# A change to a kernel

A Trainium2 kernel in raw Bass. Each change is traced through the code before it is run; then its result is given, and at the end why.

## The inputs

The reference program's inputs, by name, type and shape:

~~~text
r_dense_x: float32 [512, 128]
ids: int32 [512, 26]
tbl_0: float32 [1250, 128]
tbl_1: float32 [12500, 128]
tbl_2: float32 [1250, 128]
tbl_3: float32 [1000, 128]
tbl_4: float32 [1250, 128]
tbl_5: float32 [1250, 128]
tbl_6: float32 [125000, 128]
tbl_7: float32 [12500, 128]
tbl_8: float32 [1250, 128]
tbl_9: float32 [1000, 128]
tbl_10: float32 [1000, 128]
tbl_11: float32 [1250, 128]
tbl_12: float32 [1000, 128]
tbl_13: float32 [12500, 128]
tbl_14: float32 [12500, 128]
tbl_15: float32 [12500, 128]
tbl_16: float32 [12500, 128]
tbl_17: float32 [1250, 128]
tbl_18: float32 [12500, 128]
tbl_19: float32 [12500, 128]
tbl_20: float32 [1250, 128]
tbl_21: float32 [1250, 128]
tbl_22: float32 [1000, 128]
tbl_23: float32 [1250, 128]
tbl_24: float32 [1250, 128]
tbl_25: float32 [1000, 128]
W_top1: float32 [479, 512]
b_top1: float32 [512]
W_top2: float32 [512, 256]
b_top2: float32 [256]
W_top3: float32 [256, 1]
~~~

## The kernel

This version passes the check below. Lines that stand in the diff are not repeated here, as marked.

~~~python
from contextlib import ExitStack
import concourse.bass as bass
from concourse import mybir
F32 = mybir.dt.float32
F32R = mybir.dt.float32r
I32 = mybir.dt.int32
ALU = mybir.AluOpType
ACT = mybir.ActivationFunctionType
P = 128
TILES = 4
BATCH = TILES * P
FIELDS = 26
SLOTS = FIELDS + 1
# ... lines 14 to 21 stand in the diff
NE = len(EARLY_FIELDS)
NL = len(LATE_FIELDS)
NO = len(ONEHOT_FIELDS)
# ... lines 25 to 41 stand in the diff
H2 = 256
N1 = H1 // P
# ... lines 44 to 57 stand in the diff
        box = [(f0, g0)]
        for step_g, step_f, count in dims:
            box = [(f + n * step_f, g + n * step_g) for f, g in box for n in range(count)]
        order += box
    return order
# ... lines 63 to 97 stand in the diff
        pairs = sb("pairs", [P, PAIR_CHUNKS * P])
# ... lines 99 to 197 stand in the diff
        @block.gpsimd
        def _(pool):
            nc.gpsimd.memset(ident[:], 0.0).then_inc(blank, 1)
            pool.wait_ge(blank, 1)
            nc.gpsimd.affine_select(out=ident[:], in_=ident[:], compare_op=ALU.not_equal, fill=1.0, base=0,
                                    pattern=[[-1, P]], channel_multiplier=1).then_inc(consts_ready, 1)
# ... lines 204 to 313 stand in the diff
                            v = vecs[:, j * JQ + b * QB + q, :]
# ... lines 315 to 390 stand in the diff
                    src = bass.AP(tensor=dots[:].tensor, offset=g * 32 + f,
                                  ap=[[SLOTS * 32, P]] + [[32 * step_g + step_f, count]
                                                          for step_g, step_f, count in dims])
                    names = "abc"[:len(dims)]
                    dst = pairs[:, at:at + n]
                    if len(dims) > 1:
# ... lines 397 to 510 stand in the diff
    from concourse.bass_utils import run_bass_kernel_spmd
    row_of = {}
    for i in range(SLOTS):
        for j in range(i + 1, SLOTS):
            row_of[i, j] = len(row_of)
    order = [row_of[tuple(sorted((SLOT_FIELDS[f], SLOT_FIELDS[g])))] for f, g in pack_order()]
    w1_in = np.asarray(inputs["W_top1"])
    w1 = np.zeros(((PAIR_CHUNKS + 1) * P, H1), w1_in.dtype)
# ... lines 519 to 536 stand in the diff
    for name, a in arrays.items():
        given[f"{name}_dram"] = np.ascontiguousarray(a)
# ... lines 539 to 545 stand in the diff
~~~

## The check

Each version is built for the chip and then run in the instruction-level simulator with its race detector on. The run must end, and the outputs must be finite and agree with the reference within bounds. A version can fail by a data race, a semaphore race, a deadlock, NaN or inf, wrong values, a read of memory that it has not written, or a refusal by the build. The simulator fills memory that was never written with NaN and refuses most reads of bytes that still belong to an earlier tile.

## Change 1, to the kernel above

~~~diff
--- before.py
+++ after.py
@@ -14,8 +14,8 @@
 D = 128
 VOCAB = [1250, 12500, 1250, 1000, 1250, 1250, 125000, 12500, 1250, 1000, 1000, 1250, 1000,
          12500, 12500, 12500, 12500, 1250, 12500, 12500, 1250, 1250, 1000, 1250, 1250, 1000]
-EARLY_FIELDS = [3, 9, 10, 12, 22]
-LATE_FIELDS = [25, 0, 2, 4]
+EARLY_FIELDS = [3, 9, 10, 12, 22, 25]
+LATE_FIELDS = [0, 2, 4, 5, 8, 11]
 ONEHOT_FIELDS = EARLY_FIELDS + LATE_FIELDS
 GATHER_FIELDS = [f for f in range(FIELDS) if f not in ONEHOT_FIELDS]
 SLOT_FIELDS = EARLY_FIELDS + [FIELDS] + LATE_FIELDS + GATHER_FIELDS
@@ -25,17 +25,21 @@
 NG = len(GATHER_FIELDS)
 DENSE = NE
 KNOWN = NO + 1
-ROWS = 125
-CHUNKS = [VOCAB[f] // ROWS for f in ONEHOT_FIELDS]
-CHUNK0 = [sum(CHUNKS[:i]) for i in range(NO)]
+COUPLES = NO // 2
+EARLY_COUPLES = NE // 2
+CHUNKS = [-(-VOCAB[ONEHOT_FIELDS[2 * c]] // 125) for c in range(COUPLES)]
+CHUNK0 = [sum(CHUNKS[:c]) for c in range(COUPLES + 1)]
 MAX_CHUNKS = max(CHUNKS)
-HELD = 4
-MADE = 3
-GROUP_SIZES = [4, 4, 4, 3, 2]
-GROUPS = [range(sum(GROUP_SIZES[:i]), sum(GROUP_SIZES[:i + 1])) for i in range(len(GROUP_SIZES))]
+assert all(VOCAB[f] <= P * CHUNKS[i // 2] for i, f in enumerate(ONEHOT_FIELDS))
+HELD = 5
+WIDE = 3
+RING = 7
+AHEAD = 3
+FIRST_GROUPS = [range(0, 4), range(4, 6)]
+GROUPS = [range(0, 4), range(4, 8), range(8, 12), range(12, 14)]
 NGROUPS = len(GROUPS)
-HALF_GROUPS = [range(2), range(2, NGROUPS)]
-HALVES = [slice(0, GROUPS[1].stop), slice(GROUPS[1].stop, NG)]
+NFIRST = len(FIRST_GROUPS)
+assert FIRST_GROUPS[-1].stop == NL and GROUPS[-1].stop == NG
 JQ = P // 4
 QB = JQ // 2
 H1 = 512
@@ -44,14 +48,15 @@
 N2 = H2 // P
 N1_DVE = N1 - 1
 PACKS = [
+    (16, 0, [(1, 0, 8), (0, 1, 16)]),
+    (8, 0, [(1, 0, 8), (0, 1, 8)]),
+    (24, 0, [(1, 0, 3), (0, 1, 24)]),
+    (4, 0, [(8, 8, 3), (1, 0, 4), (0, 1, 4)]),
+    (2, 0, [(4, 4, 6), (1, 0, 2), (0, 1, 2)]),
     (1, 0, [(2, 2, 13)]),
-    (2, 0, [(4, 4, 6), (1, 0, 2), (0, 1, 2)]),
     (26, 24, [(0, 1, 2)]),
-    (4, 0, [(8, 8, 3), (1, 0, 4), (0, 1, 4)]),
-    (8, 0, [(1, 0, 8), (0, 1, 8)]),
-    (24, 16, [(1, 0, 3), (0, 1, 8)]),
-    (16, 0, [(1, 0, 11), (0, 1, 16)]),
 ]
+PACKED_AFTER = {0: 0, 2: 1, 6: 2}
 def pack_order():
     order = []
     for g0, f0, dims in PACKS:
@@ -63,35 +68,26 @@
 PAIRS = SLOTS * (SLOTS - 1) // 2
 assert sorted(pack_order()) == [(f, g) for f in range(SLOTS) for g in range(f + 1, SLOTS)]
 PAIR_CHUNKS = -(-PAIRS // P)
-LATE_AFTER = {"gram": [NE], "pairs": [NE + 1], "layer1": [NE + 2, NE + 3]}
-MAKE_BEFORE = {"dots": [NE, NE + 1], "pairs_t": [NE + 2], "h1": [NE + 3]}
-TURN_AFTER = {1: ["late"], 2: [0, 1], 3: [2], 4: [3, 4]}
-WX_AFTER, W1_AFTER, W2_AFTER = HELD, NE + 1, NE + 3
-RELOAD_AFTER = {NE + 1: 0, NE + 2: 1}
-START_GROUPS = [4]
-KEEP_CLOCK = 4
-NEXT_AFTER = {"gram": [0], "pairs": [1], "layer1": [2, 3]}
 def slot(i):
     return i if i < NE else i + 1
-def build(nc, ids_gather, ids_late_in, ids_onehot, x, tables, w1, b1, w2, b2, w3, out):
+def build(nc, ids_gather, ids_onehot, xt, tabs, tables, w1, w2, small, out):
     with ExitStack() as ctx:
         def sb(name, shape, dt=F32):
             return ctx.enter_context(nc.sbuf_tensor(name, shape, dt))
         def sem(name):
             return ctx.enter_context(nc.semaphore(name))
         ident = sb("ident", [P, P])
-        zeros = sb("zeros", [P, P])
+        pick = sb("pick", [NO, NO], F32R)
         row_ids = sb("row_ids", [P, 2, MAX_CHUNKS])
-        ids_now = sb("ids_now", [P, NG], I32)
-        ids_late = sb("ids_late", [P, NL], I32)
-        ids_wide = sb("ids_wide", [P, HELD, BATCH], I32)
+        ids_rows = sb("ids_rows", [P, NL + TILES * NG], I32)
+        ids_in = sb("ids_in", [NO, BATCH], I32)
+        ids_flat = sb("ids_flat", [NO, BATCH], F32R)
+        ids_wide = sb("ids_wide", [P, WIDE, 2, BATCH])
         table = sb("table", [P, HELD, MAX_CHUNKS, D])
-        high = sb("high", [P, HELD, MAX_CHUNKS, D], F32R)
-        low = sb("low", [P, MADE, MAX_CHUNKS, D], F32R)
-        onehot = sb("onehot", [P, MADE, MAX_CHUNKS, BATCH], F32R)
-        rows = sb("rows", [P, NG, D])
-        rows_late = sb("rows_late", [P, NL, D])
-        x_rows = sb("x_rows", [P, TILES, D])
+        high = sb("high", [P, 2, 2, MAX_CHUNKS, D], F32R)
+        low = sb("low", [P, 2, 2, MAX_CHUNKS, D], F32R)
+        onehot = sb("onehot", [P, RING, 2, BATCH], F32R)
+        rows = sb("rows", [P, NL + TILES * NG, D])
         known = sb("known", [P, KNOWN, BATCH])
         vecs = sb("vecs", [P, P, SLOTS])
         dots = sb("dots", [P, SLOTS, 32])
@@ -99,99 +95,80 @@
         pairs_t = sb("pairs_t", [P, PAIR_CHUNKS, P])
         w1_sb = sb("w1_sb", [P, PAIR_CHUNKS + 1, H1])
         w2_sb = sb("w2_sb", [P, N1, H2])
-        w3_sb = sb("w3_sb", [P, N2])
-        b1_sb = sb("b1_sb", [P, N1])
-        b2_sb = sb("b2_sb", [P, N2])
+        small_sb = sb("small_sb", [P, N1 + 2 * N2])
         h1 = sb("h1", [P, N1, P])
         h2 = sb("h2", [P, N2, P])
         y = sb("y", [1, BATCH])
+        b1_sb = small_sb[:, 0:N1]
+        b2_sb = small_sb[:, N1:N1 + N2]
+        w3_sb = small_sb[:, N1 + N2:]
         turn_ps = ctx.enter_context(nc.psum_tensor("turn_ps", [P, 2, 512], F32))
         look_ps = ctx.enter_context(nc.psum_tensor("look_ps", [P, 2, 512], F32))
         gram_ps = ctx.enter_context(nc.psum_tensor("gram_ps", [P, 2, 512], F32))
         mlp_ps = ctx.enter_context(nc.psum_tensor("mlp_ps", [P, 2, 512], F32))
-        ids_landed = [sem("ids_landed_a"), sem("ids_landed_b")]
-        ids_late_landed = sem("ids_late_landed")
-        wide_landed = [sem(f"wide_landed{i}") for i in range(NO)]
+        ids_first_landed, ids_rest_landed, ids_in_landed = sem("ids_first_landed"), sem("ids_rest_landed"), sem("ids_in_landed")
         x_landed = sem("x_landed")
         table_landed = [sem(f"table_landed{i}") for i in range(NO)]
         wx_landed, w1_landed, w2_landed, small_landed = sem("wx_landed"), sem("w1_landed"), sem("w2_landed"), sem("small_landed")
-        rows_landed = [sem(f"rows_landed{g}") for g in range(NGROUPS)]
-        rows_late_landed = sem("rows_late_landed")
-        group_begun = sem("group_begun")
+        first_landed = [sem(f"first_landed{u}") for u in range(NFIRST)]
+        rows_landed = [sem(f"rows_landed{u}") for u in range(NGROUPS)]
         blank = sem("blank")
         consts_ready = sem("consts_ready")
-        zeros_ready = sem("zeros_ready")
+        pick_ready = sem("pick_ready")
+        flat_ready = sem("flat_ready")
+        wide_made = sem("wide_made")
+        wide_ready = sem("wide_ready")
         high_ready = sem("high_ready")
         low_ready = sem("low_ready")
         onehot_ready = sem("onehot_ready")
+        chunk_done = sem("chunk_done")
+        look_saved = sem("look_saved")
         turned = sem("turned")
         turn_saved = sem("turn_saved")
-        looked = sem("looked")
-        look_saved = sem("look_saved")
         known_placed = sem("known_placed")
         gram_done = sem("gram_done")
         dots_ready = sem("dots_ready")
         pairs_packed = sem("pairs_packed")
         pairs_turned = sem("pairs_turned")
-        pairs_saved = [sem("pairs_saved_dve"), sem("pairs_saved_act")]
+        pairs_saved = [sem(f"pairs_saved{c}") for c in range(PAIR_CHUNKS)]
         h1_done = sem("h1_done")
         h1_saved = [sem("h1_saved_dve"), sem("h1_saved_act")]
         h2_done = sem("h2_done")
-        h2_saved = [sem("h2_saved_dve"), sem("h2_saved_act")]
+        h2_saved = [sem(f"h2_saved{m}") for m in range(N2)]
         y_done = sem("y_done")
         y_saved = sem("y_saved")
         out_landed = sem("out_landed")
-        ids_tiles = ids_gather.rearrange("(t p) f -> t p f", p=P)
         h_cols = [slice(n * P, (n + 1) * P) for n in range(4)]
-        def samples(i):
-            return slice(0 if i < NE else P, BATCH)
+        def samples(c):
+            return slice(0 if c < EARLY_COUPLES else P, BATCH)
+        def look_banks(c):
+            return look_ps if c % 2 == 0 else mlp_ps
+        def high_of(i):
+            return high[:, (i // 2) % 2, i % 2, 0:CHUNKS[i // 2], :]
+        def low_of(i):
+            return low[:, (i // 2) % 2, i % 2, 0:CHUNKS[i // 2], :]
         def table_of(i):
-            return table[0:ROWS, i % HELD, 0:CHUNKS[i], :]
-        def high_of(i):
-            return high[0:ROWS, i % HELD, 0:CHUNKS[i], :]
-        def low_of(i):
-            return low[0:ROWS, i % MADE, 0:CHUNKS[i], :]
+            return table[:, i % HELD, 0:CHUNKS[i // 2], :]
         def table_dma(eng, i):
-            eng.dma_start(table_of(i), tables[ONEHOT_FIELDS[i]].rearrange("(p k) d -> p k d", p=ROWS)
-                          ).then_inc(table_landed[i], 16)
-        def wide_dma(eng, i):
-            eng.dma_start(ids_wide[:, i % HELD, :],
-                          ids_onehot[i * BATCH:(i + 1) * BATCH].rearrange("(o n) -> o n", o=1)
-                          .to_broadcast([P, BATCH])).then_inc(wide_landed[i], 16)
+            eng.dma_start(table_of(i).rearrange("p k d -> p (k d)"), tabs[i]).then_inc(table_landed[i], 16)
         block = ctx.enter_context(nc.Block())
         @block.sync
         def _(sp):
-            def reload_ids(t, h):
-                for g in HALF_GROUPS[h]:
-                    sp.wait_ge(rows_landed[g], t * (16 * len(GROUPS[g])) + 16 * len(GROUPS[g]))
-                sp.dma_start(ids_now[:, HALVES[h]], ids_tiles[t + 1, :, HALVES[h]]).then_inc(ids_landed[h], 16)
-            sp.dma_start(ids_late[:], ids_late_in).then_inc(ids_late_landed, 16)
+            sp.dma_start(ids_rows[:, 0:NL + NG], ids_gather[:, 0:NL + NG]).then_inc(ids_first_landed, 16)
             table_dma(sp, 0)
-            for h in range(2):
-                sp.dma_start(ids_now[:, HALVES[h]], ids_tiles[0, :, HALVES[h]]).then_inc(ids_landed[h], 16)
-            for i in range(1, HELD):
-                wide_dma(sp, i)
-                table_dma(sp, i)
-            sp.dma_start(b1_sb[:], b1).then_inc(small_landed, 16)
-            sp.dma_start(b2_sb[:], b2).then_inc(small_landed, 16)
-            sp.dma_start(w3_sb[:], w3).then_inc(small_landed, 16)
+            sp.dma_start(ids_rows[:, NL + NG:], ids_gather[:, NL + NG:]).then_inc(ids_rest_landed, 16)
+            table_dma(sp, 2)
+            table_dma(sp, 3)
+            table_dma(sp, 4)
+            sp.dma_start(known[:, DENSE, :], xt).then_inc(x_landed, 16)
             for i in range(HELD, NO):
-                sp.wait_ge(onehot_ready, CHUNK0[i - HELD + 1])
-                wide_dma(sp, i)
                 sp.wait_ge(low_ready, i - HELD + 1)
                 table_dma(sp, i)
-                if i in RELOAD_AFTER:
-                    reload_ids(0, RELOAD_AFTER[i])
-                if i == WX_AFTER:
-                    sp.dma_start(w1_sb[:, PAIR_CHUNKS, :], w1[:, PAIR_CHUNKS * H1:]).then_inc(wx_landed, 16)
-                if i == W1_AFTER:
-                    sp.dma_start(w1_sb[:, 0:PAIR_CHUNKS, :].rearrange("p c n -> p (c n)"), w1[:, 0:PAIR_CHUNKS * H1]
-                                 ).then_inc(w1_landed, 16)
-                if i == W2_AFTER:
-                    sp.dma_start(w2_sb[:], w2.rearrange("(n p) m -> p n m", p=P)).then_inc(w2_landed, 16)
-            with sp.Fori(1, TILES - 1) as t:
-                for h in range(2):
-                    reload_ids(t, h)
+            sp.dma_start(small_sb[:], small).then_inc(small_landed, 16)
+            sp.dma_start(w1_sb[:, PAIR_CHUNKS, :], w1[:, PAIR_CHUNKS * H1:]).then_inc(wx_landed, 16)
+            sp.dma_start(w1_sb[:, 0:PAIR_CHUNKS, :].rearrange("p c n -> p (c n)"), w1[:, 0:PAIR_CHUNKS * H1]
+                         ).then_inc(w1_landed, 16)
+            sp.dma_start(w2_sb[:].rearrange("p n m -> p (n m)"), w2).then_inc(w2_landed, 16)
             sp.wait_ge(y_saved, TILES)
             sp.dma_start(out.rearrange("b o -> o b"), y[:]).then_inc(out_landed, 16)
             sp.wait_ge(out_landed, 16)
@@ -204,110 +181,76 @@
             for i, n in enumerate((8, 10)):
                 nc.gpsimd.iota(row_ids[:, i, 0:n], pattern=[[1, n]], base=0, channel_multiplier=n,
                                allow_small_or_imprecise_dtypes=True).then_inc(consts_ready, 1)
-            def gather_tile(t, first):
-                for h in range(2):
-                    pool.wait_ge(ids_landed[h], t * 16 + 16)
-                    for g in HALF_GROUPS[h]:
-                        if not first:
-                            pool.wait_ge(turned, t * NGROUPS + (g + 3 - NGROUPS))
-                            pool.sem_inc(group_begun, 1)
-                        for i in GROUPS[g]:
-                            nc.gpsimd.indirect_dma_start(
-                                rows[:, i, :], None, tables[GATHER_FIELDS[i]],
-                                bass.IndirectOffsetOnAxis(ap=ids_now[:, i:i + 1], axis=0)
-                            ).then_inc(rows_landed[g], 16)
-            pool.wait_ge(ids_late_landed, 16)
-            for i in range(NL):
-                nc.gpsimd.indirect_dma_start(
-                    rows_late[:, i, :], None, tables[LATE_FIELDS[i]],
-                    bass.IndirectOffsetOnAxis(ap=ids_late[:, i:i + 1], axis=0)).then_inc(rows_late_landed, 16)
-            gather_tile(0, True)
-            with pool.Fori(1, TILES) as t:
-                gather_tile(t, False)
+            def gather(field, at, landed):
+                nc.gpsimd.indirect_dma_start(rows[:, at, :], None, tables[field],
+                                             bass.IndirectOffsetOnAxis(ap=ids_rows[:, at:at + 1], axis=0)
+                                             ).then_inc(landed, 16)
+            pool.wait_ge(ids_first_landed, 16)
+            for u in range(NFIRST):
+                for i in FIRST_GROUPS[u]:
+                    gather(LATE_FIELDS[i], i, first_landed[u])
+            for t in range(TILES):
+                if t == 1:
+                    pool.wait_ge(ids_rest_landed, 16)
+                for u in range(NGROUPS):
+                    if t > 0:
+                        pool.wait_ge(rows_landed[u], t * 16 * len(GROUPS[u]))
+                    for i in GROUPS[u]:
+                        gather(GATHER_FIELDS[i], NL + t * NG + i, rows_landed[u])
         @block.tensor
         def _(pe):
-            def look_up(i):
-                if i >= 2:
-                    pe.wait_ge(look_saved, i - 1)
-                pe.wait_ge(high_ready, i + 1)
-                products = [(part[:, k, :], k) for part in (high_of(i), low_of(i)) for k in range(CHUNKS[i])]
-                for n, (rows_of_table, k) in enumerate(products):
-                    if n < CHUNKS[i]:
-                        pe.wait_ge(onehot_ready, CHUNK0[i] + k + 1)
-                    elif n == CHUNKS[i]:
-                        pe.wait_ge(low_ready, i + 1)
-                    mm = nc.tensor.matmul(look_ps[:, i % 2, samples(i)], rows_of_table,
-                                          onehot[0:ROWS, i % MADE, k, samples(i)],
-                                          start=(n == 0), stop=(n == len(products) - 1))
-                mm.then_inc(looked, 1)
-            def turn_group(t, u):
-                pe.wait_ge(turn_saved, t * NGROUPS + (u + 1))
+            def widen(c):
+                if c >= 1:
+                    pe.wait_ge(wide_ready, c)
+                for f in range(2):
+                    mm = nc.tensor.matmul(gram_ps[:, f, :], pick[:, 2 * c + f:2 * c + f + 1].to_broadcast([NO, P]),
+                                          ids_flat[:], start=True, stop=True)
+                mm.then_inc(wide_made, 1)
+            def product(c, f, k, part, start, stop):
+                return nc.tensor.matmul(look_banks(c)[:, f, samples(c)], part(2 * c + f)[:, k, :],
+                                        onehot[:, (CHUNK0[c] + k) % RING, f, samples(c)], start=start, stop=stop)
+            def look_up(c):
+                n = CHUNKS[c]
+                if c >= 2:
+                    pe.wait_ge(look_saved, c - 1)
+                for k in range(AHEAD):
+                    pe.wait_ge(onehot_ready, CHUNK0[c] + k + 1)
+                    for f in range(2):
+                        pe.wait_ge(high_ready, 2 * c + f + 1)
+                        product(c, f, k, high_of, k == 0, False)
+                for k in range(n):
+                    if k + AHEAD < n:
+                        pe.wait_ge(onehot_ready, CHUNK0[c] + k + AHEAD + 1)
+                        for f in range(2):
+                            product(c, f, k + AHEAD, high_of, False, False)
+                    for f in range(2):
+                        pe.wait_ge(low_ready, 2 * c + f + 1)
+                        mm = product(c, f, k, low_of, False, k == n - 1)
+                    mm.then_inc(chunk_done, 1)
+            def turn_first(u):
+                if u >= 2:
+                    pe.wait_ge(turn_saved, u - 1)
+                pe.wait_ge(first_landed[u], 16 * len(FIRST_GROUPS[u]))
+                for n, i in enumerate(FIRST_GROUPS[u]):
+                    mm = nc.tensor.transpose(turn_ps[:, u % 2, n * P:(n + 1) * P], rows[:, i, :], ident[:])
+                mm.then_inc(turned, 1)
+            def turn(t, u):
+                pe.wait_ge(turn_saved, t * NGROUPS + (NFIRST + u - 1))
                 pe.wait_ge(rows_landed[u], t * (16 * len(GROUPS[u])) + 16 * len(GROUPS[u]))
                 for n, i in enumerate(GROUPS[u]):
-                    mm = nc.tensor.transpose(turn_ps[:, u % 2, n * P:(n + 1) * P], rows[:, i, :], ident[:])
+                    mm = nc.tensor.transpose(turn_ps[:, (NFIRST + u) % 2, n * P:(n + 1) * P],
+                                             rows_at(t, i), ident[:])
                 mm.then_inc(turned, 1)
-            pe.wait_ge(zeros_ready, 1)
-            for b in range(2):
-                for q in range(0, QB, 4):
-                    nc.tensor.matmul(gram_ps[:, b, q * SLOTS:(q + 4) * SLOTS], zeros[:], zeros[:, 0:4 * SLOTS],
-                                     start=True, stop=True)
-            pe.wait_ge(consts_ready, 3)
-            pe.wait_ge(x_landed, 16)
-            for i in range(TILES):
-                mm = nc.tensor.transpose(turn_ps[:, 0, i * P:(i + 1) * P], x_rows[:, i, :], ident[:])
-            mm.then_inc(turned, 1)
-            for i in range(NE):
-                look_up(i)
-                for u in TURN_AFTER.get(i, []):
-                    if u == "late":
-                        pe.wait_ge(rows_late_landed, 16 * NL)
-                        for n in range(NL):
-                            mm = nc.tensor.transpose(turn_ps[:, 1, n * P:(n + 1) * P], rows_late[:, n, :], ident[:])
-                        mm.then_inc(turned, 1)
-                    else:
-                        turn_group(0, u)
-            def between(t, step, first, last):
-                if not last:
-                    for u in NEXT_AFTER[step]:
-                        turn_group(t + 1, u)
-                if first:
-                    for i in LATE_AFTER.get(step, []):
-                        look_up(i)
-            def layer2(done):
-                for m in range(N2):
-                    for n in range(N1):
-                        if m == 0:
-                            if n < N1_DVE:
-                                pe.wait_ge(h1_saved[0], done * N1_DVE + (n + 1 - N1_DVE))
-                            else:
-                                pe.wait_ge(h1_saved[1], done)
-                        mm = nc.tensor.matmul(look_ps[:, m, 0:P], w2_sb[:, n, m * P:(m + 1) * P],
-                                              h1[:, n, :], start=(n == 0), stop=(n == N1 - 1))
-                    mm.then_inc(h2_done, 1)
-            def layer3(done):
-                for m in range(N2):
-                    pe.wait_ge(h2_saved[m], done)
-                    mm = nc.tensor.matmul(look_ps[0:1, 0, P:2 * P], w3_sb[:, m:m + 1], h2[:, m, :],
-                                          start=(m == 0), stop=(m == N2 - 1))
-                mm.then_inc(y_done, 1)
-            def tile(t, first, last):
-                if not first:
-                    for u in START_GROUPS[:-1]:
-                        turn_group(t, u)
-                if not first:
-                    pe.wait_ge(h1_saved[0], t * N1_DVE)
-                    pe.wait_ge(h1_saved[1], t)
+            def rows_at(t, i):
+                return rows[:, NL + t * NG + i, :]
+            def dense(t):
                 for n in range(N1):
                     nc.tensor.matmul(mlp_ps[:, n // N1_DVE, h_cols[n % N1_DVE]], w1_sb[:, PAIR_CHUNKS, n * P:(n + 1) * P],
                                      known[:, DENSE, bass.ts(t, P)], start=(n % N1_DVE == 0), stop=False,
                                      skip_group_check=True)
-                if last:
-                    for _ in range(KEEP_CLOCK):
-                        nc.tensor.matmul(look_ps[:, 0, 2 * P:3 * P], zeros[:], zeros[:], start=True, stop=True)
-                if not first:
-                    turn_group(t, START_GROUPS[-1])
+            def gram(t):
                 pe.wait_ge(known_placed, t + 1)
-                pe.wait_ge(turn_saved, t * NGROUPS + NGROUPS + 2)
+                pe.wait_ge(turn_saved, t * NGROUPS + (NFIRST + NGROUPS))
                 for b in range(2):
                     for q in range(QB):
                         for j in range(4):
@@ -315,76 +258,108 @@
                             mm = nc.tensor.matmul(gram_ps[32 * j:32 * j + SLOTS, b, q * SLOTS:(q + 1) * SLOTS],
                                                   v, v, start=True, stop=True)
                 mm.then_inc(gram_done, 1)
-                if not first:
-                    layer2(t)
-                between(t, "gram", first, last)
-                pe.wait_ge(pairs_packed, t + 1)
+            def turn_pairs(t):
                 for c in range(PAIR_CHUNKS):
-                    mm = nc.tensor.transpose(gram_ps[:, c // 2, (c % 2) * P:(c % 2 + 1) * P],
-                                             pairs[:, c * P:(c + 1) * P], ident[:])
-                    if c in (1, PAIR_CHUNKS - 1):
-                        mm.then_inc(pairs_turned, 1)
-                between(t, "pairs", first, last)
-                if not first:
-                    layer3(t)
-                if first:
-                    pe.wait_ge(w1_landed, 16)
-                for n in range(N1):
-                    for c in range(PAIR_CHUNKS):
-                        if n == 0 and c % 2 == 0:
-                            pe.wait_ge(pairs_saved[c // 2], t + 1)
+                    pe.wait_ge(pairs_packed, t * PAIR_CHUNKS + (c + 1))
+                    nc.tensor.transpose(gram_ps[:, c // 2, (c % 2) * P:(c % 2 + 1) * P],
+                                        pairs[:, c * P:(c + 1) * P], ident[:]).then_inc(pairs_turned, 1)
+            def layer1(t):
+                for c in range(PAIR_CHUNKS):
+                    pe.wait_ge(pairs_saved[c], t + 1)
+                    for n in range(N1):
                         mm = nc.tensor.matmul(mlp_ps[:, n // N1_DVE, h_cols[n % N1_DVE]], w1_sb[:, c, n * P:(n + 1) * P],
                                               pairs_t[:, c, :], start=False, stop=(c == PAIR_CHUNKS - 1),
                                               skip_group_check=True)
-                    if n >= N1_DVE - 1:
-                        mm.then_inc(h1_done, 1)
-                between(t, "layer1", first, last)
+                        if c == PAIR_CHUNKS - 1:
+                            mm.then_inc(h1_done, 1)
+            def layer2(t):
+                for n in range(N1):
+                    if n < N1_DVE:
+                        pe.wait_ge(h1_saved[0], t * N1_DVE + (n + 1))
+                    else:
+                        pe.wait_ge(h1_saved[1], t + 1)
+                    for m in range(N2):
+                        mm = nc.tensor.matmul(look_ps[:, m, 0:P], w2_sb[:, n, m * P:(m + 1) * P],
+                                              h1[:, n, :], start=(n == 0), stop=(n == N1 - 1))
+                        if n == N1 - 1:
+                            mm.then_inc(h2_done, 1)
+            def layer3(t):
+                for m in range(N2):
+                    pe.wait_ge(h2_saved[m], t + 1)
+                    mm = nc.tensor.matmul(look_ps[0:1, 0, P:2 * P], w3_sb[:, m:m + 1], h2[:, m, :],
+                                          start=(m == 0), stop=(m == N2 - 1))
+                mm.then_inc(y_done, 1)
+            pe.wait_ge(pick_ready, 1)
+            pe.wait_ge(flat_ready, 1)
+            widen(0)
+            widen(1)
+            look_up(0)
+            widen(2)
+            turn_first(0)
+            look_up(1)
+            widen(3)
+            turn_first(1)
+            turn(0, 0)
+            look_up(2)
+            widen(4)
+            turn(0, 1)
+            look_up(3)
+            widen(5)
+            turn(0, 2)
+            turn(0, 3)
+            gram(0)
+            look_up(4)
+            look_up(5)
+            pe.wait_ge(look_saved, COUPLES)
+            pe.wait_ge(x_landed, 16)
             pe.wait_ge(wx_landed, 16)
-            tile(0, True, False)
-            pe.wait_ge(look_saved, NO)
+            pe.wait_ge(w1_landed, 16)
             pe.wait_ge(w2_landed, 16)
-            pe.wait_ge(small_landed, 48)
-            with pe.Fori(1, TILES - 1) as t:
-                tile(t, False, False)
-            tile(TILES - 1, False, True)
-            pe.wait_ge(y_saved, TILES - 1)
-            layer2(TILES)
-            layer3(TILES)
+            pe.wait_ge(small_landed, 16)
+            dense(0)
+            with pe.Fori(0, TILES - 1) as t:
+                turn_pairs(t)
+                turn(t + 1, 0)
+                layer1(t)
+                for u in range(1, NGROUPS):
+                    turn(t + 1, u)
+                pe.wait_ge(h1_saved[0], t * N1_DVE + N1_DVE)
+                pe.wait_ge(h1_saved[1], t + 1)
+                dense(t + 1)
+                gram(t + 1)
+                layer2(t)
+                layer3(t)
+            turn_pairs(TILES - 1)
+            layer1(TILES - 1)
+            layer2(TILES - 1)
+            layer3(TILES - 1)
         @block.vector
         def _(dve):
             copy = nc.vector.tensor_copy
-            def make_look_up(i):
-                dve.wait_ge(wide_landed[i], 16)
-                if i >= MADE:
-                    dve.wait_ge(looked, i - MADE + 1)
-                for k in range(CHUNKS[i]):
-                    nc.vector.tensor_scalar(onehot[:, i % MADE, k, samples(i)], ids_wide[:, i % HELD, samples(i)],
-                                            row_ids[:, (CHUNKS[i] - 8) // 2, k:k + 1], None, ALU.is_equal
-                                            ).then_inc(onehot_ready, 1)
-                dve.wait_ge(high_ready, i + 1)
-                nc.vector.tensor_tensor(low_of(i), table_of(i), high_of(i).bitcast(F32), ALU.subtract
-                                        ).then_inc(low_ready, 1)
-            def late_look_ups(step):
-                for i in MAKE_BEFORE.get(step, []):
-                    make_look_up(i)
-            nc.vector.memset(zeros[:], 0.0).then_inc(zeros_ready, 1)
-            nc.vector.memset(pairs[:, PAIRS:], 0.0)
-            dve.wait_ge(consts_ready, 3)
-            for i in range(NE):
-                make_look_up(i)
-            def save_h2(done):
-                dve.wait_ge(h2_done, done * 2 - 1)
-                nc.vector.tensor_scalar(h2[:, 0, :], look_ps[:, 0, 0:P], b2_sb[:, 0:1], 0.0, ALU.add,
-                                        ALU.max).then_inc(h2_saved[0], 1)
-            def tile(t, first, last):
-                if first:
-                    late_look_ups("dots")
+            def make_onehot(c, k):
+                at = CHUNK0[c] + k
+                if at >= RING:
+                    dve.wait_ge(chunk_done, at - RING + 1)
+                nc.vector.tensor_scalar(onehot[:, at % RING, :, samples(c)], ids_wide[:, c % WIDE, :, samples(c)],
+                                        row_ids[:, (CHUNKS[c] - 8) // 2, k:k + 1], None, ALU.is_equal
+                                        ).then_inc(onehot_ready, 1)
+            def make_look_up(c):
+                dve.wait_ge(wide_ready, c + 1)
+                for k in range(AHEAD):
+                    make_onehot(c, k)
+                for i in (2 * c, 2 * c + 1):
+                    dve.wait_ge(high_ready, i + 1)
+                    nc.vector.tensor_tensor(low_of(i), table_of(i), high_of(i).bitcast(F32), ALU.subtract
+                                            ).then_inc(low_ready, 1)
+                for k in range(AHEAD, CHUNKS[c]):
+                    make_onehot(c, k)
+            def pack(t):
                 dve.wait_ge(gram_done, t + 1)
                 nc.vector.transpose(dots[:], gram_ps[:, :, 0:QB * SLOTS].rearrange("p h (q g) -> p g h q", g=SLOTS)
                                     ).then_inc(dots_ready, 1)
                 dve.wait_ge(dots_ready, t + 1)
                 at = 0
-                for g, f, dims in PACKS:
+                for n_pack, (g, f, dims) in enumerate(PACKS):
                     n = 1
                     for _, _, count in dims:
                         n *= count
@@ -397,114 +372,127 @@
                         dst = dst.rearrange(f"p ({' '.join(names)}) -> p {' '.join(names)}",
                                             **{x: d[2] for x, d in zip(names, dims)})
                     ins = copy(dst, src)
+                    if n_pack in PACKED_AFTER:
+                        ins.then_inc(pairs_packed, 1)
                     at += n
-                ins.then_inc(pairs_packed, 1)
-                if first:
-                    late_look_ups("pairs_t")
-                else:
-                    save_h2(t)
-                dve.wait_ge(pairs_turned, t * 2 + 1)
-                copy(pairs_t[:, 0:2, :], gram_ps[:, 0, 0:2 * P].rearrange("p (c b) -> p c b", c=2)
-                     ).then_inc(pairs_saved[0], 1)
-                if first:
-                    late_look_ups("h1")
-                dve.wait_ge(h1_done, t * 2 + 1)
+            def save_layer1(t):
+                for c in range(2):
+                    dve.wait_ge(pairs_turned, t * PAIR_CHUNKS + (c + 1))
+                    copy(pairs_t[:, c, :], gram_ps[:, 0, c * P:(c + 1) * P]).then_inc(pairs_saved[c], 1)
                 for n in range(N1_DVE):
+                    dve.wait_ge(h1_done, t * N1 + (n + 1))
                     nc.vector.tensor_scalar(h1[:, n, :], mlp_ps[:, 0, h_cols[n]], b1_sb[:, n:n + 1],
                                             0.0, ALU.add, ALU.max).then_inc(h1_saved[0], 1)
-            dve.wait_ge(small_landed, 48)
-            tile(0, True, False)
-            with dve.Fori(1, TILES - 1) as t:
-                tile(t, False, False)
-            tile(TILES - 1, False, True)
-            save_h2(TILES)
+            nc.vector.memset(pairs[:, PAIRS:], 0.0)
+            dve.wait_ge(consts_ready, 1)
+            copy(pick[:], ident[0:NO, 0:NO]).then_inc(pick_ready, 1)
+            dve.wait_ge(ids_in_landed, 16)
+            copy(ids_flat[:], ids_in[:]).then_inc(flat_ready, 1)
+            dve.wait_ge(consts_ready, 3)
+            for c in range(COUPLES):
+                make_look_up(c)
+            dve.wait_ge(small_landed, 16)
+            for t in range(TILES):
+                pack(t)
+                save_layer1(t)
+            dve.wait_ge(h2_done, TILES * N2 - 1)
+            nc.vector.tensor_scalar(h2[:, 0, :], look_ps[:, 0, 0:P], b2_sb[:, 0:1], 0.0, ALU.add,
+                                    ALU.max).then_inc(h2_saved[0], 1)
         @block.scalar
         def _(act):
             copy = nc.scalar.copy
-            wide_dma(act, 0)
-            act.dma_start(x_rows[:], x.rearrange("(t p) d -> p t d", p=P)).then_inc(x_landed, 16)
+            act.dma_start(ids_in[:], ids_onehot).then_inc(ids_in_landed, 16)
+            table_dma(act, 1)
+            def save_wide(c):
+                act.wait_ge(wide_made, c + 1)
+                if c >= WIDE:
+                    act.wait_ge(onehot_ready, CHUNK0[c - WIDE + 1])
+                copy(ids_wide[:, c % WIDE, :, :], gram_ps[:]).then_inc(wide_ready, 1)
+            def make_high(i):
+                act.wait_ge(table_landed[i], 16)
+                if i >= 4:
+                    act.wait_ge(chunk_done, CHUNK0[i // 2 - 1])
+                copy(high_of(i), table_of(i)).then_inc(high_ready, 1)
+            def save_look_up(c):
+                act.wait_ge(chunk_done, CHUNK0[c + 1])
+                s = slot(2 * c)
+                copy(known[:, s:s + 2, samples(c)], look_banks(c)[:, :, samples(c)]).then_inc(look_saved, 1)
             def spread(bank, n):
                 return bank[:, 0:n * P].rearrange("p (s b) -> p b s", b=P)
-            def make_high(i):
-                act.wait_ge(table_landed[i], 16)
-                if i >= HELD:
-                    act.wait_ge(looked, i - HELD + 1)
-                copy(high_of(i), table_of(i)).then_inc(high_ready, 1)
-            def save_look_up(i):
-                act.wait_ge(looked, i + 1)
-                copy(known[:, slot(i), samples(i)], look_ps[:, i % 2, samples(i)]).then_inc(look_saved, 1)
             def place(t, slots):
                 return copy(vecs[:, :, slots], known[:, slots, bass.ts(t, P)].rearrange("p s b -> p b s"))
-            def save_group(t, u):
-                act.wait_ge(turned, t * NGROUPS + (u + 3))
-                copy(vecs[:, :, KNOWN + GROUPS[u].start:KNOWN + GROUPS[u].stop],
-                     spread(turn_ps[:, u % 2, :], len(GROUPS[u]))).then_inc(turn_saved, 1)
-            make_high(0)
-            act.wait_ge(turned, 1)
-            copy(known[:, DENSE, :], turn_ps[:, 0, :]).then_inc(turn_saved, 1)
-            make_high(1)
-            for i in range(NE):
-                make_high(i + 2)
-                if i == NE - 1:
-                    act.wait_ge(look_saved, NE - 1)
-                    place(0, slice(0, NE - 1))
-                save_look_up(i)
-                for u in TURN_AFTER.get(i, []):
-                    if u == "late":
-                        act.wait_ge(turned, 2)
-                        copy(vecs[:, :, NE + 1:KNOWN], spread(turn_ps[:, 1, :], NL)).then_inc(turn_saved, 1)
-                    else:
-                        save_group(0, u)
-            act.wait_ge(turn_saved, 1)
-            act.wait_ge(look_saved, NE)
-            place(0, slice(NE - 1, NE + 1)).then_inc(known_placed, 1)
-            def between(t, step, first, last):
-                if not last:
-                    for u in NEXT_AFTER[step]:
-                        save_group(t + 1, u)
-                if first:
-                    for i in LATE_AFTER.get(step, []):
-                        save_look_up(i)
-            def save_h2(done):
-                act.wait_ge(h2_done, done * 2)
-                nc.scalar.activation(h2[:, 1, :], look_ps[:, 1, 0:P], ACT.Relu,
-                                     bias=b2_sb[:, 1:2]).then_inc(h2_saved[1], 1)
-            def save_y(t, done):
-                act.wait_ge(y_done, done)
+            def save_first(u):
+                act.wait_ge(turned, u + 1)
+                g = FIRST_GROUPS[u]
+                copy(vecs[:, :, NE + 1 + g.start:NE + 1 + g.stop], spread(turn_ps[:, u % 2, :], len(g))
+                     ).then_inc(turn_saved, 1)
+            def save_turn(t, u):
+                act.wait_ge(turned, NFIRST + t * NGROUPS + u + 1)
+                g = GROUPS[u]
+                copy(vecs[:, :, KNOWN + g.start:KNOWN + g.stop], spread(turn_ps[:, (NFIRST + u) % 2, :], len(g))
+                     ).then_inc(turn_saved, 1)
+            def save_h2(t, m):
+                act.wait_ge(h2_done, t * N2 + m + 1)
+                nc.scalar.activation(h2[:, m, :], look_ps[:, m, 0:P], ACT.Relu,
+                                     bias=b2_sb[:, m:m + 1]).then_inc(h2_saved[m], 1)
+            def save_y(t):
+                act.wait_ge(y_done, t + 1)
                 copy(y[:, bass.ts(t, P)], look_ps[0:1, 0, P:2 * P]).then_inc(y_saved, 1)
-            def tile(t, first, last):
-                if first:
-                    for i in range(NE + 2, NO):
-                        make_high(i)
-                if not first:
-                    for u in START_GROUPS:
-                        save_group(t, u)
-                if not last:
-                    act.wait_ge(gram_done, t + 1)
-                    if not first:
-                        place(t + 1, slice(0, KNOWN)).then_inc(known_placed, 1)
-                if not first:
-                    save_h2(t)
-                between(t, "gram", first, last)
-                act.wait_ge(pairs_turned, t * 2 + 2)
-                copy(pairs_t[:, 2, :], gram_ps[:, 1, 0:P]).then_inc(pairs_saved[1], 1)
-                between(t, "pairs", first, last)
-                if not first:
-                    save_y(t - 1, t)
-                act.wait_ge(h1_done, t * 2 + 2)
+            def save_layer1(t):
+                act.wait_ge(pairs_turned, t * PAIR_CHUNKS + PAIR_CHUNKS)
+                copy(pairs_t[:, 2, :], gram_ps[:, 1, 0:P]).then_inc(pairs_saved[2], 1)
+            def save_h1(t):
+                act.wait_ge(h1_done, t * N1 + N1)
                 nc.scalar.activation(h1[:, N1_DVE, :], mlp_ps[:, 1, h_cols[0]], ACT.Relu,
                                      bias=b1_sb[:, N1_DVE:N1]).then_inc(h1_saved[1], 1)
-                between(t, "layer1", first, last)
-                if first:
-                    act.wait_ge(look_saved, NO)
+            save_wide(0)
+            make_high(0)
+            make_high(1)
+            save_wide(1)
+            make_high(2)
+            make_high(3)
+            save_look_up(0)
+            save_wide(2)
+            make_high(4)
+            make_high(5)
+            save_first(0)
+            save_look_up(1)
+            save_wide(3)
+            make_high(6)
+            make_high(7)
+            save_first(1)
+            save_turn(0, 0)
+            save_look_up(2)
+            save_wide(4)
+            make_high(8)
+            make_high(9)
+            act.wait_ge(x_landed, 16)
+            act.wait_ge(look_saved, EARLY_COUPLES)
+            place(0, slice(0, NE + 1)).then_inc(known_placed, 1)
+            save_turn(0, 1)
+            save_look_up(3)
+            save_wide(5)
+            make_high(10)
+            make_high(11)
+            save_turn(0, 2)
+            save_turn(0, 3)
+            save_look_up(4)
+            save_look_up(5)
+            act.wait_ge(small_landed, 16)
+            for t in range(TILES):
+                save_layer1(t)
+                if t < TILES - 1:
+                    save_turn(t + 1, 0)
+                    if t == 0:
+                        act.wait_ge(look_saved, COUPLES)
                     place(t + 1, slice(0, KNOWN)).then_inc(known_placed, 1)
-            act.wait_ge(small_landed, 48)
-            tile(0, True, False)
-            with act.Fori(1, TILES - 1) as t:
-                tile(t, False, False)
-            tile(TILES - 1, False, True)
-            save_h2(TILES)
-            save_y(TILES - 1, TILES)
+                save_h1(t)
+                if t < TILES - 1:
+                    for u in range(1, NGROUPS):
+                        save_turn(t + 1, u)
+                    save_h2(t, 0)
+                save_h2(t, 1)
+                save_y(t)
 def kernel(**inputs):
     import numpy as np
     import concourse.bacc as bacc
@@ -519,18 +507,24 @@
     w1[:PAIRS] = w1_in[np.array(order)]
     w1[PAIR_CHUNKS * P:] = w1_in[PAIRS:]
     ids = np.asarray(inputs["ids"])
+    by_tile = ids.reshape(TILES, P, FIELDS)
+    small = np.concatenate([np.asarray(inputs["b_top1"]).reshape(N1, P).T,
+                            np.asarray(inputs["b_top2"]).reshape(N2, P).T,
+                            np.asarray(inputs["W_top3"]).reshape(N2, P).T], axis=1)
     arrays = {
-        "ids_gather": ids[:, GATHER_FIELDS],
-        "ids_late": ids[:P, LATE_FIELDS],
-        "ids_onehot": ids[:, ONEHOT_FIELDS].T.reshape(-1),
-        "x": inputs["r_dense_x"],
+        "ids_gather": np.concatenate([by_tile[0][:, LATE_FIELDS]] + [by_tile[t][:, GATHER_FIELDS] for t in range(TILES)],
+                                     axis=1),
+        "ids_onehot": ids[:, ONEHOT_FIELDS].T,
+        "xt": np.asarray(inputs["r_dense_x"]).T,
         "w1": w1.reshape(PAIR_CHUNKS + 1, P, H1).transpose(1, 0, 2).reshape(P, -1),
-        "b1": np.asarray(inputs["b_top1"]).reshape(N1, P).T,
-        "w2": inputs["W_top2"],
-        "b2": np.asarray(inputs["b_top2"]).reshape(N2, P).T,
-        "w3": np.asarray(inputs["W_top3"]).reshape(N2, P).T,
+        "w2": np.asarray(inputs["W_top2"]).reshape(N1, P, H2).transpose(1, 0, 2).reshape(P, -1),
+        "small": small,
     }
-    for f in range(FIELDS):
+    for i, f in enumerate(ONEHOT_FIELDS):
+        tab = np.zeros((P * CHUNKS[i // 2], D), np.float32)
+        tab[:VOCAB[f]] = inputs[f"tbl_{f}"]
+        arrays[f"tab_{i}"] = tab.reshape(P, -1)
+    for f in LATE_FIELDS + GATHER_FIELDS:
         arrays[f"tbl_{f}"] = inputs[f"tbl_{f}"]
     nc = bacc.Bacc("TRN2", target_bir_lowering=False, num_devices=1)
     given, dram = {}, {}
@@ -539,7 +533,7 @@
         dram[name] = nc.dram_tensor(f"{name}_dram", given[f"{name}_dram"].shape,
                                     mybir.dt.from_np(given[f"{name}_dram"].dtype), kind="ExternalInput").ap()
     out = nc.dram_tensor("out_dram", (BATCH, 1), F32, kind="ExternalOutput").ap()
-    build(nc, dram["ids_gather"], dram["ids_late"], dram["ids_onehot"], dram["x"], [dram[f"tbl_{f}"] for f in range(FIELDS)],
-          dram["w1"], dram["b1"], dram["w2"], dram["b2"], dram["w3"], out)
+    build(nc, dram["ids_gather"], dram["ids_onehot"], dram["xt"], [dram[f"tab_{i}"] for i in range(NO)],
+          {f: dram[f"tbl_{f}"] for f in LATE_FIELDS + GATHER_FIELDS}, dram["w1"], dram["w2"], dram["small"], out)
     result = run_bass_kernel_spmd(nc, [given], core_ids=[0])
     return result.results[0]["out_dram"]
~~~

### Trace

1. Hunks in order.
 - Constants: 12 one-hot fields in 6 couples. CHUNKS=[8,8,8,10,10,10], CHUNK0=[0,8,16,24,34,44,54], NE=6, NL=6, NG=14, KNOWN=13. PACKS is reordered with `PACKED_AFTER`.
 - Buffers: `pick`, `ids_flat`, `ids_wide`, `onehot` as a ring of 7, `rows` with 62 slots, `small_sb`. `zeros` is gone.
 - Semaphores: `chunk_done`, `wide_made`, `wide_ready`, per-chunk `pairs_packed` and `pairs_saved`.
 - Queues: SP, Pool, PE, DVE and ACT streams are rewritten. PE keeps one Fori; `gram_ps` also holds the widened ids.
 - Host: padded tables, transposed x and joined small weights.

2. Does it fit? Bytes per partition: ident 512, pick 48, row_ids 80, ids_rows 248, ids_in and ids_flat 4096, ids_wide 12288, table 25600, high 20480, low 20480, onehot 28672, rows 31744, known 26624, vecs 13824, dots 3456, pairs and pairs_t 3072, w1 8192, w2 4096, small 32, h1 2048, h2 1024, y 2048. The sum is 208664, against about 212992 usable (the Trainium skill, "SBUF — State Buffer": 224 KiB less 16 KiB). It fits by 4328 bytes. PSUM is four tensors of two banks, eight in all.

3. Do the packs cover the pairs? Sizes are 128, 64, 72, 48, 24, 13, 2, total 351. Ends are 128, 192, 264, 312, 336, 349, 351. Chunk 0 ends with pack 0, chunk 1 (256) inside pack 2, chunk 2 with pack 6 plus the memset tail. `PACKED_AFTER = {0: 0, 2: 1, 6: 2}` matches, and gives three increments a tile, as `t * PAIR_CHUNKS + (c + 1)` expects.

4. Ids. `pick` is a 12x12 identity, and column 2c+f broadcast to 128 columns selects one row of ids. Ids reach 1249, 11 significant bits. Writers come first: `pick_ready` follows `consts_ready` 1 (ident), and `flat_ready` follows the DMA. `row_ids` p*n+k agrees with `tab.reshape(P, -1)`, padded with zeros.

5. Does the onehot ring deadlock? Couple 0: DVE makes 0, 1, 2, then both lows, then 3 to 6; chunk 7 needs `chunk_done` 1. PE at k=0 needs onehot 4 and gives `chunk_done` 1; at k=4 it needs onehot 8, which is then available. Couple 2 (16 to 23): 18 needs chunk_done 12. Last, 53 needs 47. No cycle.

6. Slot reuse. low(4) overwrites couple 0, but onehot 18 before it waited for chunk_done 12, above 8. For c=5, onehot 46 waits for 40, above 34. `make_high(4)` waits for CHUNK0[1]=8 and `make_high(10)` for 34. Table DMA i waits for low_ready i-4, after both readers. `save_wide(3)` waits for onehot 8. All are closed by those waits.

7. PE against ACT order. PE: widen 0, widen 1, look 0, widen 2, first 0, look 1, widen 3, first 1, turn 0, look 2, widen 4, turn 1, look 3, widen 5, turns 2 and 3, gram 0, look 4, look 5. ACT's list has the matching saves, with highs 8 to 11 before they are needed. `gram(0)` needs turn_saved 6, given by `save_turn(0, 3)`, which follows `save_wide(5)` on ACT. The widen values are therefore read before gram overwrites them. They also fill partitions 27 to 31, so the removed zero matmuls leave no unwritten bytes for the DVE transpose.

8. Gathers. `rows` slots are never reused, and index `NL + t * NG + i` is the same for ids and rows. Pool waits for the previous tile's full count before raising `rows_landed[u]` again. Late `known` columns 0:128 stay unwritten, but `place(0, slice(0, NE + 1))` skips them.

9. Tile loop, t=0, middle t=1, last t=3. turn(t+1,u) waits 4(t+1)+u+1, the save of the bank's former use. `dense(t + 1)` waits for both h1_saved. `gram(t+1)` follows layer1(t), which waited for all three pairs_saved. layer2(1) against save_y(0): pairs_saved[2]=2 follows save_y on ACT. Last: DVE waits for h2_done 7, which is tile 3, m=0; its h2_saved[0] increment comes after PE consumed 3. No hang and no stale value.

10. Are PSUM banks kept apart now? Pair transposes go to `gram_ps[:, c // 2, ...]`: c=0 and c=1 are both bank 0. Before, the increment came only at c=1 and the last. Now each transpose does `.then_inc(pairs_turned, 1)`, and DVE does `dve.wait_ge(pairs_turned, t * PAIR_CHUNKS + (c + 1))`. At t=0 DVE reads bank 0, columns 0:128, at value 1. PE's transpose c=1 into bank 0, columns 128:256, waits only for `pairs_packed` 2. No wait orders that write against the read. All partitions are involved, so the quadrants are equal.

11. The same question for layer 1. Now c is outer, so in the last c the stop matmuls n=0, 1, 2 run consecutively into mlp_ps bank 0, each incrementing h1_done. DVE waits for `t * N1 + (n + 1)`: at value 1 it reads columns 0:128 of bank 0 while PE goes on to n=1 and n=2 in that bank without any wait. The removed form incremented first at n=2, when bank 0 was complete. The Trainium skill ("PSUM — Partial Sum Buffer") says such a TensorE write and VectorE read in one bank and quadrant collide even at disjoint columns, and asks for guarding by bank, not address.

12. Other bank pairs. layer2 puts m in separate banks. layer3 writes bank 0 only after h2_saved[0]. Look-ups alternate look_ps and mlp_ps, guarded by look_saved. Turn banks are guarded by turn_saved. These close.

13. Weighing: counts, ring, space and order hold. What remains is the unordered sharing of a bank: gram_ps bank 0 at the first pair turn, then mlp_ps bank 0 in layer 1, every tile. Bytes are disjoint, so a detector that compares only bytes would let it through, which leaves real doubt. By the bank rule the forecast is a PSUM bank conflict.

Verdict before the run: it fails with a data race (chance of passing: 46 in 100).

### Result

The version was refused by the build.

~~~text
AssertionError: a register-held lhsT / LDWEIGHTS address is not supported with float32 operands
  line 536, in kernel: build(nc, dram["ids_gather"], dram["ids_onehot"], dram["xt"], [dram[f"tab_{i}"] for i in range(NO)],
  line 200, in build: @block.tensor
  line 322, in _: turn(t + 1, 0)
  line 241, in turn: mm = nc.tensor.transpose(turn_ps[:, (NFIRST + u) % 2, n * P:(n + 1) * P],
~~~

## Trying a fix

The build refuses a float32 stationary operand whose address sits in a register. The message's line 322 is `turn(t + 1, 0)` inside `with pe.Fori(0, TILES - 1) as t:`, and line 241 is the transpose in `turn`. Its data operand, the stationary one, is `rows_at(t, i)`, which is `rows[:, NL + t * NG + i, :]`. With t from the loop, that start moves by 14 slots a turn and needs a register; `turn(0, u)` has a fixed address. The change set this off by giving `rows` a slot per tile, where the old loop read `rows[:, i, :]`. The later `turn(t + 1, u)` has the same slip. A repair can make t a build-time number. Unrolling this one loop mends both calls and keeps the per-tile slots and early gathers; `pack` and the ACT tile loop are already unrolled.

~~~diff
--- before.py
+++ after.py
@@ -318,5 +318,5 @@
             pe.wait_ge(small_landed, 16)
             dense(0)
-            with pe.Fori(0, TILES - 1) as t:
+            for t in range(TILES - 1):
                 turn_pairs(t)
                 turn(t + 1, 0)
~~~

With t equal to 0, 1 and 2, every transpose address is fixed, and the order of instructions and all wait counts stay the same. No memory or semaphore is added; only the TensorE program grows. The main risk is a fault that the refusal hid: the bank sharing of steps 10 and 11 remains, since the patch does not touch it. Its bytes are disjoint, so a check by bytes passes it. A pass is the likelier result. Chance of passing: 71 in 100.

The patched version failed with a data race.

~~~text
PsumBankConflict: PSUM bank conflict (core 0): DVE READ(gram_ps) and the earlier PE WRITE(gram_ps) both use PSUM bank 4, partitions 0-31, and nothing orders them: the earlier instruction is PE instruction #382 and engine DVE is only synchronized with PE instructions through #381. Two engines may not access one 2048-byte PSUM bank within the same 32-partition quadrant at the same time, reads included and whether or not their bytes overlap (here partitions 0-127 on PE and 0-127 on DVE): the bank is one single-ported RAM per partition and the hardware does not arbitrate. On trn2 the NEFF runs to completion and NRT reports TRAINIUM_NC_ERROR_TYPE_PSUM_COLLISION (NRT_EXEC_COMPLETED_WITH_ERR, code 1004), a colliding read can return corrupted data and a colliding Activation or DVE write is mostly dropped; measured for every pairing of a PE write, an Activation read or write and a DVE read or write in one block, clean across quadrants and across banks. Order the two with a semaphore wait, or put them on different banks. (neuron-cc's scheduler fences such pairs, in a pass concourse does not ru
~~~

### A second try, on top of the first

The first fault is gone: the version now builds and runs, and the bank sharing that the refusal hid shows, as steps 10 and 11 foresaw. PE instruction #382, with DVE synchronized through #381, matches the transposes of c=1 and c=0 in `turn_pairs`: both write bank 0 of `gram_ps`, and DVE reads c=0 after `pairs_turned` reaches 1. The message is cut at its end. The same slip stands in `save_layer1` for `h1_done`: the first read of `mlp_ps` bank 0 needs only n=0, while n=1 and n=2 write that bank. A repair can hold each read until the bank's last write: two transposes, N1_DVE stop matmuls. DVE's waits are the place, because every `pairs_turned`, `h1_done` and `pairs_saved` increment then keeps its meaning for PE and ACT.

~~~diff
--- before.py
+++ after.py
@@ -378,8 +378,8 @@
             def save_layer1(t):
                 for c in range(2):
-                    dve.wait_ge(pairs_turned, t * PAIR_CHUNKS + (c + 1))
+                    dve.wait_ge(pairs_turned, t * PAIR_CHUNKS + 2)
                     copy(pairs_t[:, c, :], gram_ps[:, 0, c * P:(c + 1) * P]).then_inc(pairs_saved[c], 1)
                 for n in range(N1_DVE):
-                    dve.wait_ge(h1_done, t * N1 + (n + 1))
+                    dve.wait_ge(h1_done, t * N1 + N1_DVE)
                     nc.vector.tensor_scalar(h1[:, n, :], mlp_ps[:, 0, h_cols[n]], b1_sb[:, n:n + 1],
                                             0.0, ALU.add, ALU.max).then_inc(h1_saved[0], 1)
~~~

After two transposes PE's next one goes to `gram_ps` bank 1, and after three stop matmuls the n=3 one goes to `mlp_ps` bank 1, so DVE has bank 0 alone. No cycle arises: `pack` raises all three `pairs_packed` counts before these waits, and the awaited matmuls need no save from within the loop they release. The banks of `turn_ps` are ordered by their save counts, and those of `look_ps` by theirs and, after `save_y`, by `pairs_saved[2]`. What weighs against it is a later hidden fault, such as values never yet compared. Chance of passing: 82 in 100.

The patched version passed the check.

The run confirms that the build accepts the unrolled loop and that no conflict remains for the check; it was not run on a chip. The two patches together cure both faults. The first gives up the PE loop. The second gives up only the overlap of DVE's reads with later PE writes to the same bank, which is the fault itself. The run before it had reported step 10's conflict alone, not step 11's. The `h1_done` wait was tested only together with the `pairs_turned` wait, so the run does not prove it needed by itself.

## Why change 1 failed

The build's rule decides: a float32 stationary operand needs an address known when the kernel is built. Before the change the constant slot `rows[:, i, :]` met it inside `Fori`.

Behind it lay a second fault. By the Trainium skill ("PSUM — Partial Sum Buffer"), accesses of two engines to PSUM must be ordered with semaphores by bank and quadrant, not by bytes. The old kernel signalled DVE only after the last write to each bank it read.

On a chip. The build refuses this version, so no program exists and nothing reaches a chip.

The trace in hindsight. Step 9 was incomplete: it ran "t=0, middle t=1, last t=3" as if `t` were a Python number, and checked waits and banks but not where the address of the transposed rows is held. Step 8 checked the index `NL + t * NG + i` for agreement between rows and ids, not for legality as a stationary address, although step 1 had noted that "PE keeps one Fori". Step 13's "counts, ring, space and order hold" left that out too, so the verdict named a data race where the build refused.

That race was real, though hidden. Once the loop was unrolled, the check reported the conflict of step 10. Step 13's doubt, that a detector comparing only bytes would let it through, did not apply: the detector goes by bank and quadrant. The patched version passes, which bears out the ring, the waits and the values for the check.

To carry over. When a change makes an operand's address depend on a loop index, check whether that index is held in a register, as a `Fori` index is, and whether the operand is a float32 matmul's or transpose's stationary side, before tracing waits.
